# A change to a kernel

A Trainium2 kernel in Tile for eight cores. Each change is traced through the code before it is run; then its result is given, and at the end why.

## The inputs

From the reference program:

~~~python
kernel_name = 'mk_adj_preln_d2_adj_r2_e0e623'
~~~

The reference program's inputs, by name, type and shape, before any split over the cores:

~~~text
x: bfloat16 [3327, 256]
adj: bfloat16 [3327, 3327]
L0_gnn_W_sa: bfloat16 [256, 256]
L0_gnn_a_sa: bfloat16 [1, 512]
L0_gnn_W_gcnb: bfloat16 [256, 256]
L0_gnn_b_gcnb: bfloat16 [256]
L0_gnn_Wa: bfloat16 [1, 512]
L0_gnn_ba: bfloat16 [1]
L0_gnn_Wb: bfloat16 [1, 512]
L0_gnn_bb: bfloat16 [1]
L1_gnn_weight: bfloat16 [256, 256]
L1_gnn_bias: bfloat16 [256]
L1_gnn_node_w: bfloat16 [256, 1]
L1_gnn_edge_w: bfloat16 [256, 256]
~~~

## The kernel

This version passes the check below.

~~~python
import concourse.bass as bass
from concourse import mybir
from concourse.masks import make_identity
BF = mybir.dt.bfloat16
F32 = mybir.dt.float32
ACT = mybir.ActivationFunctionType
ALU = mybir.AluOpType
AX = mybir.AxisListType
N = 3327
RL = 416
SL = 3328
BIG = 9.0e15
EPS = 1e-5
NR = [128, 128, 128, 32]
OFF = [0, 128, 256, 384]
def input_shard_spec():
    return {}
def kernel(tc, ins, outs):
    nc = tc.nc
    x, adj, out = ins["x"], ins["adj"], outs[0]
    W_sa, a_sa = ins["L0_gnn_W_sa"], ins["L0_gnn_a_sa"]
    W_g, b_g = ins["L0_gnn_W_gcnb"], ins["L0_gnn_b_gcnb"]
    Wa, ba, Wb, bb = ins["L0_gnn_Wa"], ins["L0_gnn_ba"], ins["L0_gnn_Wb"], ins["L0_gnn_bb"]
    W1, b1 = ins["L1_gnn_weight"], ins["L1_gnn_bias"]
    nw, Ew = ins["L1_gnn_node_w"], ins["L1_gnn_edge_w"]
    G = [list(range(8))]
    MM = nc.tensor.matmul
    V, A, P = nc.vector, nc.scalar, nc.gpsimd
    pid = nc.partition_id()
    base = nc.snap(pid * RL)
    with (
        tc.sbuf_pool(name="cst", bufs=1) as cst,
        tc.sbuf_pool(name="wk", bufs=2) as wk,
        tc.psum_pool(name="pb", bufs=2) as pb,
        tc.psum_pool(name="psm", bufs=4) as psm,
    ):
        def big():
            return pb.tile([128, 2, 512], F32, name="big", tag="big")
        def small(shape, dt):
            return psm.tile(shape, dt, name="small", tag="small")
        def sb(shape, dt, name, tag=None):
            return cst.tile(shape, dt, name=name, tag=tag or name)
        ms_scope = tc.manual_schedule(engines={mybir.EngineType.PE, mybir.EngineType.DVE, mybir.EngineType.Activation,
                                               mybir.EngineType.Pool, mybir.EngineType.SP})
        ms_scope.__enter__()
        xl = sb([128, 4, 256], BF, "xl")
        nc.sync.dma_start(out=xl[:, 0:3, :], in_=x[bass.ds(base, 384), :].rearrange("(b q) d -> q b d", b=3))
        qbase = nc.snap(pid * 415 + (pid * 6 + 6) // 7 + 384)
        nc.sync.dma_start(out=xl[0:32, 3, :], in_=x[bass.ds(qbase, 32), :])
        adjb = sb([128, 3, SL], BF, "adjb")
        adjq = sb([128, 832], BF, "adjq")
        def load_adj(b):
            nc.sync.dma_start(out=adjb[:, b, 0:N], in_=adj[bass.ds(base + 128 * b, 128), :])
        def load_adjq():
            for g in range(4):
                n = 832 if g < 3 else 831
                nc.sync.dma_start(out=adjq[32 * g:32 * g + 32, 0:n], in_=adj[bass.ds(qbase, 32), 832 * g:832 * g + n])
        wsx = sb([128, 2, 262], BF, "wsx")
        A.dma_start(out=wsx[:, :, 0:256], in_=W_sa[:, :].rearrange("(a p) k -> p a k", a=2))
        vrow = sb([12, 128], BF, "vrow")
        A.dma_start(out=vrow[8:12, :], in_=a_sa[0, :].rearrange("(r k) -> r k", k=128))
        A.dma_start(out=vrow[0:4, :], in_=Wa[0, :].rearrange("(r k) -> r k", k=128))
        A.dma_start(out=vrow[4:8, :], in_=Wb[0, :].rearrange("(r k) -> r k", k=128))
        wgx = sb([128, 2, 258], BF, "wgx")
        nc.sync.dma_start(out=wgx[:, :, 0:256], in_=W_g[:, :].rearrange("(a p) k -> p a k", a=2))
        load_adj(0)
        load_adj(1)
        bgr = sb([1, 258], BF, "bgr")
        ew = sb([128, 2, 256], BF, "ew")
        w1x = sb([128, 2, 258], BF, "w1x")
        b1b = sb([128, 256], BF, "b1b")
        def late_loads(src):
            V.tensor_copy(adjb[0:1, 2, 0:1], src)
            load_adj(2)
            load_adjq()
            nc.sync.dma_start(out=ew[:], in_=Ew[:, :].rearrange("(a p) k -> p a k", a=2))
            nc.sync.dma_start(out=w1x[:, :, 0:256], in_=W1[:, :].rearrange("(a p) k -> p a k", a=2))
            nc.sync.dma_start(out=w1x[:, :, 256:257], in_=nw[:, :].rearrange("(a p) o -> p a o", a=2))
            nc.sync.dma_start(out=b1b[:], in_=b1[:].unsqueeze(0).to_broadcast([128, 256]))
        sra = sb([128, 26], F32, "sra")
        ga = sb([128, 26, 258], BF, "ga")
        hda = sb([128, 26, 258], BF, "hda")
        h1Ta = sb([128, 24, 2, 128], BF, "h1Ta")
        h1Tq = sb([128, 8, 2, 32], BF, "h1Tq")
        supa = sb([128, 26, 258], BF, "supa")
        lga = sb([128, 26], F32, "lga")
        fin = sb([128, 24, 256], BF, "fin")
        finq = sb([32, 8, 256], BF, "finq")
        cc_scope = tc.collective(replica_groups=G, sems=24, shared_outs=[
            sra[:], ga[:], hda[:], h1Ta[:], h1Tq[:], supa[:, :, 0:256], lga[:], fin[:], finq[:]])
        cc = cc_scope.__enter__()
        free_sems = list(cc.sems)
        nhalf = sb([128, 4], F32, "nhalf")
        V.memset(nhalf[:], -0.5)
        scr = sb([128, 1], F32, "scr")
        A.activation(scr[:], nhalf[:, 0:1], ACT.Exp)
        ident = sb([128, 128], BF, "ident")
        make_identity(nc, ident[:])
        ones = sb([128, 512], BF, "ones")
        V.memset(ones[:], 1.0)
        V.memset(supa[:, :, 256:258], 1.0)
        onesf = sb([128, 128], F32, "onesf")
        V.memset(onesf[:], 1.0)
        identf = sb([128, 128], F32, "identf")
        V.tensor_copy(identf[:], ident[:])
        sel4 = sb([128, 32], F32, "sel4")
        V.tensor_reduce(sel4[:], ident[:].rearrange("p (g i) -> p i g", g=4), axis=AX.X, op=ALU.add)
        dupm = sb([128, 1], F32, "dupm")
        V.tensor_scalar(dupm[:], identf[:, 112:113], -1.0e30, None, op0=ALU.mult)
        pr = sb([128, 4, 6], F32, "pr")
        V.memset(pr[:], 0.0)
        lgl = sb([128, 4], F32, "lgl")
        V.memset(lgl[:], 0.0)
        P.dma_start(out=bgr[:, 0:256], in_=b_g[:].unsqueeze(0))
        P.dma_start(out=bgr[:, 256:257], in_=ba[:].unsqueeze(0))
        P.dma_start(out=bgr[:, 257:258], in_=bb[:].unsqueeze(0))
        def warm(n):
            jk = small([128, 512], F32)
            for i in range(n):
                MM(jk[:], lhsT=ones[:, 0:128], rhs=ones[:], start=True, stop=True)
        def send(pairs):
            s = free_sems.pop(0)
            inc = 0
            for dst, src, pat, sizes in pairs:
                inc += cc.remote_dma_broadcast_einops(dst, src, remote_sem=s, repeat=pat, **({"sizes": sizes} if sizes else {}))
            cc.wait_inc(s, inc, acquire=[d for d, _, _, _ in pairs])
        def send_rows(dst, src, b, w):
            if b < 3:
                send([(dst[:, 8 * b:8 * b + 8, 0:w], src[:, b, 0:w], "R q d -> S q R d", None)])
            else:
                send([(dst[:, 24:26, 0:w], src[0:32, 3, 0:w], "R (h p) d -> S (R p) h d", {"h": 2})])
        def send_cols(dst, src):
            send([(dst[:, 0:24].rearrange("q (b R) -> q b R", b=3), src[:, 0:3], "R q b -> S q b R", None),
                  (dst[:, 24:26], src[0:32, 3:4], "R (h p) o -> S (R p) (h o)", {"h": 2})])
        def norm_act(src, dst, b, nr, mv, rs):
            V.scalar_tensor_tensor(rs[:nr, 1:2], mv[:nr, 0:1], -1.0, rs[:nr, 0:1], op0=ALU.mult, op1=ALU.mult)
            A.activation(dst[:nr, b, :], src[:nr, b, :], ACT.Relu, bias=rs[:nr, 1:2], scale=rs[:nr, 0:1])
        def norm_dve(src, dst, b, nr, mv, rs):
            y = wk.tile([128, 256], BF, name="y", tag="y", bufs=2)
            V.tensor_scalar(y[:nr], src[:nr, b, :], mv[:nr, 0:1], rs[:nr, 0:1], op0=ALU.subtract, op1=ALU.mult)
            V.tensor_scalar(dst[:nr, b, :], y[:nr], 0.0, None, op0=ALU.max)
        h0l = sb([128, 4, 256], BF, "h0l")
        h0T = sb([128, 2, RL], BF, "h0T")
        ss = sb([128, 4, 2], F32, "ss")
        nsr = sb([128, 4], F32, "nsr")
        DC = sb([128, 4, 2], F32, "DC")
        gl = sb([128, 4, 258], BF, "gl")
        hdl = sb([128, 4, 258], BF, "hdl")
        vcol = sb([128, 12], BF, "vcol")
        wsT = sb([128, 2, 256], BF, "wsT")
        urep = sb([128, 2, 2, 128], BF, "urep")
        warm(4)
        tw = small([128, 2, 2, 128], BF)
        for kc in range(2):
            for a in range(2):
                nc.tensor.transpose(tw[:, kc, a, :], wsx[:, a, 128 * kc:128 * kc + 128], ident[:])
        A.copy(wsT[:], tw[:].rearrange("p k a d -> p k (a d)"))
        warm(2)
        vt = small([128, 12], BF)
        nc.tensor.transpose(vt[:], vrow[:], ident[0:12, 0:12])
        warm(2)
        mv0 = sb([128, 4, 2], F32, "mv0")
        rs0 = sb([128, 4, 2], F32, "rs0")
        s0 = sb([128, 4, 6], F32, "s0")
        def bn(b):
            V.bn_stats(s0[:NR[b], b, :], xl[:NR[b], b, :])
        def ag(b):
            V.bn_aggr(mv0[:NR[b], b, :], s0[:NR[b], b, :])
        def ep(b):
            V.tensor_scalar(rs0[:NR[b], b, 1:2], mv0[:NR[b], b, 1:2], EPS, None, op0=ALU.add)
            P.tensor_tensor(rs0[:NR[b], b, 0:1], rs0[:NR[b], b, 1:2], nhalf[:NR[b], 0:1], op=ALU.pow)
        bn(0)
        bn(1)
        ag(0)
        bn(2)
        ep(0)
        ag(1)
        bn(3)
        ep(1)
        ag(2)
        V.tensor_copy(vcol[:], vt[:])
        ep(2)
        ag(3)
        norm_act(xl, h0l, 0, 128, mv0[:, 0, :], rs0[:, 0, :])
        ep(3)
        up = small([128, 2, 2], F32)
        for a in range(2):
            for kc in range(2):
                MM(up[:, a, :], lhsT=wsT[:, kc, 128 * a:128 * a + 128],
                   rhs=vcol[:, 8:12].rearrange("p (s k) -> p k s", k=2)[:, kc, :], start=(kc == 0), stop=(kc == 1))
        warm(4)
        norm_dve(xl, h0l, 1, 128, mv0[:, 1, :], rs0[:, 1, :])
        def turn_h0(b, eng):
            o, nr = OFF[b], NR[b]
            tp = small([128, 2, 128], BF)
            for a in range(2):
                nc.tensor.transpose(tp[:, a, :nr], h0l[:nr, b, 128 * a:128 * a + 128], ident[:nr, :nr])
            (V.tensor_copy if eng is V else A.copy)(h0T[:, :, o:o + nr], tp[:, :, :nr])
        turn_h0(0, A)
        uv = wsx[:, :, 256:260].rearrange("p a (s t) -> p a s t", t=2)
        V.tensor_copy(uv[:, :, :, 0], up[:])
        vv = vcol[:, 0:8].rearrange("p (w i a) -> p a i w", w=2, i=2)
        norm_act(xl, h0l, 2, 128, mv0[:, 2, :], rs0[:, 2, :])
        V.tensor_tensor(uv[:, :, :, 1], up[:], uv[:, :, :, 0], op=ALU.subtract)
        V.tensor_copy(wsx[:, :, 260:262], vv[:, :, 1, :])
        V.tensor_copy(wgx[:, :, 256:258], vv[:, :, 0, :])
        turn_h0(1, V)
        norm_dve(xl, h0l, 3, 32, mv0[:, 3, :], rs0[:, 3, :])
        P.tensor_copy(urep[:], wsx[:, :, 256:258].unsqueeze(3).to_broadcast([128, 2, 2, 128]))
        p1, p2 = {}, {}
        def project(b, w):
            o, nr = OFF[b], NR[b]
            t, n, p = ((wsx, 262, p1), (wgx, 258, p2))[w]
            for a in range(2):
                MM(p[b][:nr, 0:n], lhsT=h0T[:, a, o:o + nr], rhs=t[:, a, :], start=(a == 0), stop=(a == 1))
        for b in range(2):
            pp = big()
            p1[b], p2[b] = pp[:, 0, :], pp[:, 1, :]
        project(0, 0)
        project(1, 0)
        turn_h0(2, A)
        turn_h0(3, V)
        p1[2] = small([128, 512], F32)
        p1[3] = small([128, 512], F32)
        project(2, 0)
        project(3, 0)
        project(0, 1)
        project(1, 1)
        for b in range(4):
            V.tensor_copy(pr[:NR[b], b, :], p1[b][:NR[b], 256:262])
        prv = pr[:, :, 0:4].rearrange("p b (s t) -> p b s t", t=2)
        V.tensor_tensor(ss[:], prv[:, :, :, 0], prv[:, :, :, 1], op=ALU.add)
        V.tensor_scalar(nsr[:], ss[:, :, 1], -0.99, None, op0=ALU.mult)
        send_cols(sra, nsr)
        A.activation(DC[:], ss[:], ACT.Exp, scale=-0.01)
        def hd(b, eng):
            nr = NR[b]
            if eng is V:
                V.tensor_scalar(hdl[:nr, b, 0:256], p1[b][:nr, 0:256], DC[:nr, b, 1:2], None, op0=ALU.mult)
            else:
                A.activation(hdl[:nr, b, 0:256], p1[b][:nr, 0:256], ACT.Copy, scale=DC[:nr, b, 1:2])
        def g_out(b, eng):
            (V.tensor_copy if eng is V else A.copy)(gl[:NR[b], b, :], p2[b][:NR[b], 0:258])
            send_rows(ga, gl, b, 258)
        g_out(0, V)
        hd(0, A)
        g_out(1, A)
        slp = small([128, RL], F32)
        for k in range(4):
            MM(slp[:], lhsT=urep[:, k % 2, k // 2, :], rhs=h0T[:, k % 2, :], start=(k == 0), stop=(k == 3))
        slb = sb([128, RL], F32, "slb")
        A.copy(slb[:], slp[:])
        adjT = sb([128, 26, RL], BF, "adjT")
        qc = sb([128, 3, 256], BF, "qc")
        def evac(eng, dst, src):
            (V.tensor_copy if eng is V else A.copy)(dst, src)
        def chunk_group(dst, pick, o, n, eng):
            c0 = 8 * n
            w = min(8, 26 - c0)
            tp = small([128, 8, 128], BF)
            for c in range(c0, c0 + w):
                nc.tensor.transpose(tp[:, c - c0, :], pick(c), ident[:])
            evac(eng, dst[:, c0:c0 + w, o:o + 128], tp[:, :w, :])
        def quad_repeat(src, E_):
            qx = wk.tile([128, 2, 4, 32], BF, name="qx", tag="qx")
            E_.tensor_copy(qx[:], src[:, 384:448].rearrange("p (h k) -> p h k", h=2).unsqueeze(2).to_broadcast([128, 2, 4, 32]))
            return qx
        def quad_transposes(dst, src, qx, eng):
            tp = small([128, 8, 128], BF)
            for e in range(2):
                for b in range(3):
                    nc.tensor.transpose(tp[:, 3 * e + b, :], src[:, 448 * e + 128 * b:448 * e + 128 * b + 128], ident[:])
            for h in range(2):
                nc.tensor.transpose(tp[:, 6 + h, :], qx[:, h].rearrange("p g k -> p (g k)"), ident[:])
            for e in range(2):
                evac(eng, dst[:, 0:24, 384:416].rearrange("p (b g e) i -> p e b g i", b=3, e=2)[:, e],
                              tp[:, 3 * e:3 * e + 3, :].rearrange("p b (g i) -> p b g i", g=4))
            for g in range(4):
                V.tensor_copy(dst[32 * g:32 * g + 32, 24:26, 384:416], tp[32 * g:32 * g + 32, 6:8, 32 * g:32 * g + 32])
        def gather_quads(b, E_):
            av = adjb[:, b, 0:2912].rearrange("p (R i) -> p R i", R=7)
            qv = qc[:, b, :].rearrange("p (h R k) -> p h R k", h=2, R=8)
            E_.tensor_copy(qv[:, :, 0:7, :], av[:, :, 384:416].rearrange("p R (h k) -> p h R k", h=2))
            E_.tensor_copy(qv[:, :, 7, :], adjb[:, b, 3295:3327].rearrange("p (h k) -> p h k", h=2))
            E_.memset(qc[:, b, 112:113], 0.0)
        def adj_group(b, n, eng):
            def pick(c):
                if c < 24:
                    o = (c % 8) * RL + 128 * (c // 8)
                    return adjb[:, b, o:o + 128]
                return qc[:, b, 128 * (c - 24):128 * (c - 24) + 128]
            chunk_group(adjT, pick, OFF[b], n, eng)
        def mask_in_place(ap):
            P.tensor_scalar(ap, ap, BIG, -BIG, op0=ALU.mult, op1=ALU.add)
        adjr = sb([128, 832], BF, "adjr")
        def gather_adjq(E_):
            for e in range(2):
                E_.tensor_copy(adjr[:, 448 * e:448 * e + 384], adjq[:, RL * e:RL * e + 384])
            rv = adjr[:, 384:448].rearrange("p (h e k) -> p h e k", h=2, e=2)
            for e in range(2):
                n = 128 if e == 0 else 96
                E_.tensor_copy(rv[:n, :, e, :], adjq[:n, RL * e + 384:RL * e + 416].rearrange("p (h k) -> p h k", h=2))
            E_.tensor_copy(rv[96:128, :, 1, :], adjq[96:128, 799:831].rearrange("p (h k) -> p h k", h=2))
            E_.memset(adjr[96:128, 400:401], 0.0)
        E = sb([128, 26, RL], BF, "E", tag="E")
        def exps(c0, c1):
            for c in range(c0, c1):
                A.activation(E[:, c, :], slb[:], ACT.Exp, bias=sra[:, c:c + 1], scale=-0.99)
        def mins(lo, hi, cs):
            for c0 in cs:
                c1 = min(26, c0 + 4)
                V.tensor_tensor(E[:, c0:c1, lo:hi], E[:, c0:c1, lo:hi], adjT[:, c0:c1, lo:hi], op=ALU.min)
        def rows_agg(acc, lhs, rhs, bs, w, c0=0, c1=26):
            for c in range(c0, c1):
                for n, b in enumerate(bs):
                    MM(acc[n][:, 0:w], lhsT=lhs[:, c, OFF[b]:OFF[b] + 128], rhs=rhs[:, c, 0:w], start=(c == 0), stop=False if w == 258 else (c == 25))
        def quad_agg(lhs, rhs, w):
            qp = small([128, 258], F32)
            for c in range(26):
                g = c % 4
                MM(qp[32 * g:32 * g + 32, 0:w], lhsT=lhs[:, c, 384:416], rhs=rhs[:, c, 0:w], start=(c < 4), stop=(c >= 22),
                   tile_position=(0, 32 * g), skip_group_check=True)
            qs = wk.tile([128, 258], F32, name="qs", tag="qs")
            A.copy(qs[:, 0:w], qp[:, 0:w])
            return qs
        xh = sb([128, 4, 256], F32, "xh")
        t1 = sb([128, 4, 256], F32, "t1")
        cga = sb([128, 4], F32, "cga")
        def gates(b, pt):
            nr = NR[b]
            gt = wk.tile([128, 2], F32, name="gt", tag="gt", bufs=4)
            V.tensor_tensor(gt[:nr], pt[:nr, 256:258], pr[:nr, b, 4:6], op=ALU.add)
            A.activation(gt[:nr], gt[:nr], ACT.Tanh, scale=0.5)
            yield
            V.tensor_scalar(gt[:nr], gt[:nr], 0.5, 0.5, op0=ALU.mult, op1=ALU.add)
            yield
            V.tensor_tensor(cga[:nr, b:b + 1], gt[:nr, 0:1], DC[:nr, b, 0:1], op=ALU.mult)
            if b < 2:
                V.tensor_scalar(t1[:nr, b, :], pt[:nr, 0:256], gt[:nr, 1:2], None, op0=ALU.mult)
            else:
                A.activation(t1[:nr, b, :], pt[:nr, 0:256], ACT.Copy, scale=gt[:nr, 1:2])
            yield
        x1 = sb([128, 4, 256], F32, "x1")
        xb = xh
        h1l = sb([128, 4, 256], BF, "h1l")
        h1T = sb([128, 4, 2, 128], BF, "h1T")
        supl = sb([128, 4, 256], BF, "supl")
        qT = sb([128, 2, RL], BF, "qT")
        Mhl = sb([128, 2, 2, 256], BF, "Mhl")
        def tail(b, px):
            nr = NR[b]
            cs = wk.tile([128, 2], F32, name="cs", tag="cs", bufs=4)
            V.tensor_scalar(cs[:nr, 0:1], px[:nr, 256:257], DC[:nr, b, 0:1], 1e-5, op0=ALU.mult, op1=ALU.add)
            yield
            V.reciprocal(cs[:nr, 0:1], cs[:nr, 0:1])
            yield
            V.tensor_tensor(cs[:nr, 1:2], cs[:nr, 0:1], cga[:nr, b:b + 1], op=ALU.mult)
            yield
            z = t1[:, b, :]
            V.scalar_tensor_tensor(z[:nr], px[:nr, 0:256], cs[:nr, 1:2], t1[:nr, b, :], op0=ALU.mult, op1=ALU.add)
            A.activation(z[:nr], z[:nr], ACT.Tanh, scale=0.5)
            yield
            V.scalar_tensor_tensor(x1[:nr, b, :], z[:nr], 0.5, xh[:nr, b, :], op0=ALU.mult, op1=ALU.add)
            yield
            st = wk.tile([128, 6], F32, name="st", tag="st", bufs=4)
            V.bn_stats(st[:nr], x1[:nr, b, :])
            yield
            mv = wk.tile([128, 2], F32, name="mv", tag="mv", bufs=4)
            V.bn_aggr(mv[:nr], st[:nr])
            yield
            rs = wk.tile([128, 2], F32, name="rs", tag="rs", bufs=4)
            V.tensor_scalar(rs[:nr, 1:2], mv[:nr, 1:2], EPS, None, op0=ALU.add)
            P.tensor_tensor(rs[:nr, 0:1], rs[:nr, 1:2], nhalf[:nr, 0:1], op=ALU.pow)
            yield
            norm_act(x1, h1l, b, nr, mv, rs)
            yield
            tp = small([128, 2, 128], BF)
            for a in range(2):
                nc.tensor.transpose(tp[:, a, :nr], h1l[:nr, b, 128 * a:128 * a + 128], ident[:nr, :nr])
            V.tensor_copy(h1T[:, b, :, :nr], tp[:, :, :nr])
            if b < 3:
                send([(h1Ta[:, 8 * b:8 * b + 8, :, :], h1T[:, b, :, :], "R p a f -> S p R a f", None)])
            else:
                send([(h1Tq[:], h1T[:, 3, :, 0:32], "R p a f -> S p R a f", None)])
            P.tensor_tensor(xb[:nr, b, :], x1[:nr, b, :], b1b[:nr], op=ALU.add)
            yield
        def step(n, *gens):
            for _ in range(n):
                for g in gens:
                    next(g)
        def sup_of(b):
            nr = NR[b]
            sp = small([128, 257], F32)
            for a in range(2):
                MM(sp[:nr, :], lhsT=h1T[:, b, a, :nr], rhs=w1x[:, a, 0:257], start=(a == 0), stop=(a == 1))
            A.copy(supl[:nr, b, :], sp[:nr, 0:256])
            A.copy(lgl[:nr, b:b + 1], sp[:nr, 256:257])
        def sup_send(b):
            send_rows(supa, supl, b, 256)
        def q_of(b, eng):
            nr, o = NR[b], OFF[b]
            qp = small([128, 2, 128], F32)
            for a1 in range(2):
                for k in range(4):
                    MM(qp[:, a1, :nr], lhsT=Mhl[:, k // 2, k % 2, 128 * a1:128 * a1 + 128], rhs=h1T[:, b, k % 2, :nr], start=(k == 0), stop=(k == 3))
            evac(eng, qT[:, :, o:o + nr], qp[:, :, :nr])
        ems = {}
        mxs = {}
        TAG = {0: "ga", 1: "hda", 2: "adjT"}
        def em_of(b):
            if b not in ems:
                full = {0: [128, 26, 129], 1: [128, 26, 129], 2: [128, 26, 208]}[b]
                t = sb(full, F32, "em%d" % b, tag=TAG[b])
                ems[b] = t[:].rearrange("p c k -> p (c k)")
                mxs[b] = wk.tile([128, 7], F32, name="mx", tag="mx", bufs=3)
                V.memset(mxs[b][:], -3.0e38)
            return ems[b]
        def scores_gen(b, kb, halves=True):
            em, mx = em_of(b), mxs[b]
            o = OFF[b]
            ep = big()
            if kb < 3:
                for h in range(2):
                    for a in range(2):
                        MM(ep[:, h, :].rearrange("p (R q) -> p R q", R=4), lhsT=qT[:, a, o:o + 128],
                           rhs=h1Ta[:, 8 * kb + 4 * h:8 * kb + 4 * h + 4, a, :], start=(a == 0), stop=(a == 1))
                yield
                av = adjb[:, b, :].rearrange("p (R i) -> p R i", R=8)[:, :, 128 * kb:128 * kb + 128]
                for h0, h1 in (((0, 1), (1, 2)) if halves else ((0, 2),)):
                    V.tensor_tensor_reduce(
                        em[:, 1024 * kb + 512 * h0:1024 * kb + 512 * h1].rearrange("p (R q) -> p R q", q=128),
                        ep[:, h0:h1, :].rearrange("p h (R q) -> p (h R) q", R=4), av[:, 4 * h0:4 * h1],
                        scale=1.0, scalar=-3.0e38, op0=ALU.add, op1=ALU.max, accum_out=mx[:, 2 * kb + h0:2 * kb + h0 + 1])
                    yield
            else:
                for h in range(2):
                    for a in range(2):
                        MM(ep[:, 0, 128 * h:128 * h + 128].rearrange("p (R k) -> p R k", R=8), lhsT=qT[:, a, o:o + 128],
                           rhs=h1Tq[:, :, a, 16 * h:16 * h + 16], start=(a == 0), stop=(a == 1))
                V.tensor_tensor_reduce(em[:, 3072:3328], ep[:, 0, 0:256], qc[:, b, :],
                                       scale=1.0, scalar=-3.0e38, op0=ALU.add, op1=ALU.max, accum_out=mx[:, 6:7])
        def scores(b, kb):
            for _ in scores_gen(b, kb, False):
                pass
        def neg_max(src, nr):
            nm = wk.tile([128, 1], F32, name="nm", tag="nm", bufs=4)
            V.tensor_scalar(nm[:nr], src, -1.0, 0.5 * BIG, op0=ALU.mult, op1=ALU.min)
            return nm
        pT = None
        ps = {}
        def probs(b):
            m = wk.tile([128, 1], F32, name="m", tag="m", bufs=4)
            V.tensor_reduce(m[:], mxs[b][:], axis=AX.X, op=ALU.max)
            nm = neg_max(m[:], 128)
            p = wk.tile([128, SL], BF, name="p", tag="p")
            for lo, hi in ((0, 1024), (1024, 2048), (2048, 3328)):
                A.activation(p[:, lo:hi], ems[b][:, lo:hi], ACT.Exp, bias=nm[:])
            ps[b] = p
        def turn(b, n, eng):
            chunk_group(pT, lambda c: ps[b][:, 128 * c:128 * c + 128], OFF[b], n, eng)
        emq = sb([128, 832], F32, "emq")
        mxq = sb([128, 2], F32, "mxq")
        pq = sb([128, 832], BF, "pq")
        def quad_scores():
            ep = big()
            for g in range(4):
                r = slice(32 * g, 32 * g + 32)
                kw = dict(tile_position=(0, 32 * g), skip_group_check=True)
                for e in range(2):
                    for a in range(2):
                        MM(ep[r, e, 0:384].rearrange("p (b q) -> p b q", b=3), lhsT=qT[:, a, 384:416],
                           rhs=h1Ta[:, :, a, :].rearrange("p (b R) q -> p b R q", b=3)[:, :, 2 * g + e, :], start=(a == 0), stop=(a == 1), **kw)
                for h in range(2):
                    for a in range(2):
                        MM(ep[r, 0, 384 + 32 * h:416 + 32 * h].rearrange("p (e k) -> p e k", e=2), lhsT=qT[:, a, 384:416],
                           rhs=h1Tq[:, 2 * g:2 * g + 2, a, 16 * h:16 * h + 16], start=(a == 0), stop=(a == 1), **kw)
            for n, (lo, hi) in enumerate(((0, 448), (448, 832))):
                V.tensor_tensor_reduce(emq[:, lo:hi], ep[:, n, 0:hi - lo], adjr[:, lo:hi], scale=1.0, scalar=-3.0e38,
                                       op0=ALU.add, op1=ALU.max, accum_out=mxq[:, n:n + 1])
            m = wk.tile([128, 1], F32, name="m", tag="m", bufs=4)
            V.tensor_reduce(m[:], mxq[:], axis=AX.X, op=ALU.max)
            yield
            mt = small([1, 128], F32)
            nc.tensor.transpose(mt[:], m[:], identf[:])
            mg = wk.tile([1, 32], F32, name="mg", tag="mg")
            V.tensor_reduce(mg[:], mt[:].rearrange("o (g i) -> o i g", g=4), axis=AX.X, op=ALU.max)
            mr = wk.tile([1, 4, 32], F32, name="mr", tag="mr")
            V.tensor_copy(mr[:], mg[:].unsqueeze(1).to_broadcast([1, 4, 32]))
            yield
            mb = small([128, 1], F32)
            MM(mb[:], lhsT=mr[:].rearrange("o g i -> o (g i)"), rhs=onesf[0:1, 0:1], start=True, stop=True)
            nm = neg_max(mb[:], 128)
            yield
            A.activation(pq[:], emq[:], ACT.Exp, bias=nm[:])
            yield
        natz = sb([128, 4], F32, "natz")
        def node_softmax():
            V.tensor_tensor(lga[:, 24:25], lga[:, 24:25], dupm[:], op=ALU.add)
            m = wk.tile([128, 1], F32, name="m", tag="m", bufs=4)
            V.tensor_reduce(m[:], lga[:], axis=AX.X, op=ALU.max)
            yield
            mt = small([1, 128], F32)
            nc.tensor.transpose(mt[:], m[:], identf[:])
            m1 = wk.tile([1, 1], F32, name="m1", tag="m1")
            V.tensor_reduce(m1[:], mt[:], axis=AX.X, op=ALU.max)
            yield
            mb = small([128, 1], F32)
            MM(mb[:], lhsT=onesf[0:1, :], rhs=m1[:], start=True, stop=True)
            nm = wk.tile([128, 1], F32, name="nm", tag="nm", bufs=4)
            V.tensor_scalar(nm[:], mb[:], -1.0, None, op0=ALU.mult)
            yield
            ex = wk.tile([128, 26], F32, name="ex", tag="ex")
            zs = wk.tile([128, 1], F32, name="zs", tag="zs")
            A.activation(ex[:], lga[:], ACT.Exp, bias=nm[:], accum_out=zs[:])
            A.activation(natz[:], lgl[:], ACT.Exp, bias=nm[:])
            yield
            zp = small([128, 1], F32)
            MM(zp[:], lhsT=onesf[:], rhs=zs[:], start=True, stop=True)
            rz = wk.tile([128, 1], F32, name="rz", tag="rz")
            V.reciprocal(rz[:], zp[:])
            V.tensor_scalar(natz[:], natz[:], rz[:], None, op0=ALU.mult)
            yield
        of = sb([128, 4, 256], BF, "of")
        def finish(b, po):
            nr = NR[b]
            f = wk.tile([128, 2], F32, name="f", tag="f", bufs=4)
            V.tensor_scalar(f[:nr, 0:1], po[:nr, 256:257], 1e-30, None, op0=ALU.max)
            V.reciprocal(f[:nr, 0:1], f[:nr, 0:1])
            V.tensor_tensor(f[:nr, 1:2], f[:nr, 0:1], natz[:nr, b:b + 1], op=ALU.mult)
            V.scalar_tensor_tensor(of[:nr, b, :], po[:nr, 0:256], f[:nr, 1:2], xb[:nr, b, :], op0=ALU.mult, op1=ALU.add)
            if b < 3:
                send([(fin[:, 8 * b:8 * b + 8, :], of[:, b, :], "R q d -> S q R d", None)])
                nc.sync.dma_start(out=out[0:2912, :].rearrange("(R i) d -> i R d", R=7)[128 * b:128 * b + 128], in_=fin[:, 8 * b:8 * b + 7, :])
                nc.sync.dma_start(out=out[2912 + 128 * b:2912 + 128 * b + 128, :], in_=fin[:, 8 * b + 7, :])
            else:
                send([(finq[:], of[0:32, 3, :], "R q d -> S q R d", None)])
                nc.sync.dma_start(out=out[0:2912, :].rearrange("(R i) d -> i R d", R=7)[384:416], in_=finq[:, 0:7, :])
                nc.sync.dma_start(out=out[3296:3327, :], in_=finq[1:32, 7, :])
        pos = {}
        def out_agg(b, c0=0, c1=26):
            if b not in pos:
                pos[b] = small([128, 258], F32)
            for c in range(c0, c1):
                MM(pos[b][:, 0:257], lhsT=pT[:, c, OFF[b]:OFF[b] + 128], rhs=supa[:, c, 0:257], start=(c == 0), stop=(c == 25))
        def combine(qs, w):
            cp = small([128, 258], F32)
            MM(cp[0:32, 0:w], lhsT=sel4[:], rhs=qs[:, 0:w], start=True, stop=(w == 257))
            return cp
        def load_m():
            tp = small([128, 2, 2, 128], BF)
            for kc in range(2):
                for a in range(2):
                    nc.tensor.transpose(tp[:, kc, a, :], ew[:, a, 128 * kc:128 * kc + 128], ident[:])
            A.copy(ewT[:], tp[:].rearrange("p k a d -> p k (a d)"))
            yield
            for a in range(2):
                mp = small([128, 256], F32)
                for kc in range(2):
                    MM(mp[:], lhsT=ewT[:, kc, 128 * a:128 * a + 128], rhs=ewT[:, kc, :], start=(kc == 0), stop=(kc == 1))
                A.copy(Mhl[:, 0, a, :], mp[:])
                V.tensor_tensor(Mhl[:, 1, a, :], mp[:], Mhl[:, 0, a, :], op=ALU.subtract)
            yield
        ewT = sb([128, 2, 256], BF, "ewT")
        def masks(b):
            mask_in_place(adjb[:, b, 0:4 * RL])
            mask_in_place(adjb[:, b, 4 * RL:N])
            mask_in_place(qc[:, b, :])
        adj_group(0, 0, V)
        pp = big()
        p2[2], p2[3] = pp[:, 0, :], pp[:, 1, :]
        project(2, 1)
        project(3, 1)
        hd(1, A)
        hd(2, A)
        hd(3, A)
        g_out(2, V)
        g_out(3, A)
        V.tensor_copy(hdl[:, :, 256:258], DC[:, :, 1:2].to_broadcast([128, 4, 2]))
        for b in range(4):
            send_rows(hda, hdl, b, 258)
        adj_group(1, 0, V)
        adj_group(0, 1, V)
        adj_group(1, 1, V)
        exps(0, 16)
        tacc = big()
        tac = [tacc[:, 0, :], tacc[:, 1, :]]
        rows_agg(tac, adjT, ga, (0, 1), 258, 0, 8)
        adj_group(0, 2, V)
        adj_group(1, 2, V)
        gather_quads(0, V)
        gather_quads(1, V)
        rows_agg(tac, adjT, ga, (0, 1), 258, 8, 16)
        adj_group(0, 3, V)
        adj_group(1, 3, V)
        late_loads(E[0:1, 6, 0:1])
        exps(16, 26)
        rows_agg(tac, adjT, ga, (0, 1), 258, 16, 26)
        for n in range(2):
            MM(tacc[:, n, 0:258], lhsT=ones[0:1, 0:128], rhs=bgr[:], start=False, stop=True)
        for b in range(4):
            P.tensor_scalar(xh[:NR[b], b, :], xl[:NR[b], b, :], 1.0, 0.5, op0=ALU.mult, op1=ALU.add)
        masks(0)
        masks(1)
        gather_quads(2, P)
        gather_adjq(P)
        qx = quad_repeat(adjr, P)
        mins(0, 256, range(0, 26, 4))
        xacc = big()
        xac = [xacc[:, 0, :], xacc[:, 1, :]]
        rows_agg(xac, E, hda, (0, 1), 257, 0, 16)
        adj_group(2, 0, V)
        adj_group(2, 1, V)
        rows_agg(xac, E, hda, (0, 1), 257, 16, 18)
        g0, g1 = gates(0, tac[0]), gates(1, tac[1])
        step(1, g0, g1)
        quad_transposes(adjT, adjr, qx, V)
        adj_group(2, 3, V)
        step(2, g0, g1)
        rows_agg(xac, E, hda, (0, 1), 257, 18, 22)
        adj_group(2, 2, A)
        lm = load_m()
        next(lm)
        rows_agg(xac, E, hda, (0, 1), 257, 22, 26)
        mq = iter(range(0, 26, 4))
        def more_mins(n):
            mins(256, 416, [c for _, c in zip(range(n), mq)])
        more_mins(3)
        masks(2)
        mask_in_place(adjr[:])
        t0, t1_ = tail(0, xac[0]), tail(1, xac[1])
        step(4, t0, t1_)
        more_mins(1)
        ta2 = small([128, 258], F32)
        rows_agg([ta2], adjT, ga, (2,), 258)
        MM(ta2[:, 0:258], lhsT=ones[0:1, 0:128], rhs=bgr[:], start=False, stop=True)
        step(4, t0, t1_)
        tq = quad_agg(adjT, ga, 258)
        more_mins(2)
        step(1, t0, t1_)
        more_mins(1)
        next(lm)
        xa2 = small([128, 258], F32)
        rows_agg([xa2], E, hda, (2,), 257, 0, 4)
        step(1, t0, t1_)
        g2 = gates(2, ta2)
        step(1, g2)
        rows_agg([xa2], E, hda, (2,), 257, 4, 10)
        tq = combine(tq, 258)
        MM(tq[0:32, 0:258], lhsT=ones[0:1, 0:32], rhs=bgr[:], start=False, stop=True)
        g3 = gates(3, tq)
        step(1, g3)
        step(2, g2, g3)
        rows_agg([xa2], E, hda, (2,), 257, 10, 26)
        t2 = tail(2, xa2)
        xq = quad_agg(E, hda, 257)
        step(4, t2)
        q_of(0, A)
        xq = combine(xq, 257)
        q_of(1, A)
        tl = tail(3, xq)
        step(1, tl)
        step(1, t2)
        step(1, tl)
        step(1, t2)
        step(1, tl)
        step(2, t2)
        step(1, tl)
        step(1, t2)
        step(2, tl)
        pT = sb([128, 26, RL], BF, "pT", tag="E")
        sup_of(0)
        sup_of(1)
        sg = scores_gen(0, 0)
        step(1, sg)
        step(1, t2)
        step(2, tl)
        sup_send(0)
        step(1, sg)
        step(1, tl)
        step(1, sg)
        step(1, tl)
        sup_send(1)
        scores(0, 1)
        q_of(2, A)
        scores(1, 0)
        q_of(3, A)
        sup_of(2)
        sup_of(3)
        sup_send(2)
        sup_send(3)
        send_cols(lga, lgl)
        scores(0, 3)
        scores(0, 2)
        probs(0)
        scores(1, 1)
        scores(1, 3)
        scores(1, 2)
        probs(1)
        turn(0, 0, V)
        scores(2, 0)
        turn(0, 1, V)
        scores(2, 1)
        turn(0, 2, V)
        turn(0, 3, V)
        scores(2, 3)
        out_agg(0, 0, 8)
        scores(2, 2)
        probs(2)
        nsm = node_softmax()
        next(nsm)
        qg = quad_scores()
        next(qg)
        out_agg(0, 8, 16)
        next(nsm)
        next(qg)
        turn(1, 0, V)
        next(nsm)
        next(nsm)
        out_agg(0, 16, 26)
        next(qg)
        next(nsm)
        next(qg)
        turn(1, 1, V)
        finish(0, pos[0])
        turn(1, 2, V)
        turn(1, 3, V)
        out_agg(1, 0, 13)
        turn(2, 0, V)
        turn(2, 1, V)
        out_agg(1, 13, 26)
        turn(2, 2, V)
        turn(2, 3, V)
        finish(1, pos[1])
        qx = quad_repeat(pq, V)
        out_agg(2, 0, 13)
        quad_transposes(pT, pq, qx, A)
        out_agg(2, 13, 26)
        finish(2, pos[2])
        finish(3, combine(quad_agg(pT, supa, 257), 257))
        cc_scope.__exit__(None, None, None)
        ms_scope.__exit__(None, None, None)
~~~

## The check

Each version is built for the chip and then run in the instruction-level simulator with its race detector on. The run must end, and the outputs must be finite and agree with the reference within bounds. A version can fail by a data race, a semaphore race, a deadlock, NaN or inf, wrong values, a read of memory that it has not written, or a refusal by the build. The simulator fills memory that was never written with NaN and refuses most reads of bytes that still belong to an earlier tile. Tile gives a tile its slot at its first write; tiles of one tag take their slots in the order in which the code first writes them, while other ready work may be reordered; a deadlock over slots is found when the kernel is built.

## Change 1, to the kernel above

~~~diff
--- before.py
+++ after.py
@@ -61,19 +61,19 @@
         A.dma_start(out=vrow[8:12, :], in_=a_sa[0, :].rearrange("(r k) -> r k", k=128))
         A.dma_start(out=vrow[0:4, :], in_=Wa[0, :].rearrange("(r k) -> r k", k=128))
         A.dma_start(out=vrow[4:8, :], in_=Wb[0, :].rearrange("(r k) -> r k", k=128))
+        ew = sb([128, 2, 256], BF, "ew")
+        A.dma_start(out=ew[:], in_=Ew[:, :].rearrange("(a p) k -> p a k", a=2))
         wgx = sb([128, 2, 258], BF, "wgx")
         nc.sync.dma_start(out=wgx[:, :, 0:256], in_=W_g[:, :].rearrange("(a p) k -> p a k", a=2))
         load_adj(0)
         load_adj(1)
         bgr = sb([1, 258], BF, "bgr")
-        ew = sb([128, 2, 256], BF, "ew")
         w1x = sb([128, 2, 258], BF, "w1x")
         b1b = sb([128, 256], BF, "b1b")
         def late_loads(src):
             V.tensor_copy(adjb[0:1, 2, 0:1], src)
             load_adj(2)
             load_adjq()
-            nc.sync.dma_start(out=ew[:], in_=Ew[:, :].rearrange("(a p) k -> p a k", a=2))
             nc.sync.dma_start(out=w1x[:, :, 0:256], in_=W1[:, :].rearrange("(a p) k -> p a k", a=2))
             nc.sync.dma_start(out=w1x[:, :, 256:257], in_=nw[:, :].rearrange("(a p) o -> p a o", a=2))
             nc.sync.dma_start(out=b1b[:], in_=b1[:].unsqueeze(0).to_broadcast([128, 256]))
@@ -149,6 +149,24 @@
         vcol = sb([128, 12], BF, "vcol")
         wsT = sb([128, 2, 256], BF, "wsT")
         urep = sb([128, 2, 2, 128], BF, "urep")
+        ewT = sb([128, 2, 256], BF, "ewT")
+        Mhl = sb([128, 2, 2, 256], BF, "Mhl")
+        def load_m():
+            tp = small([128, 2, 2, 128], BF)
+            for kc in range(2):
+                for a in range(2):
+                    nc.tensor.transpose(tp[:, kc, a, :], ew[:, a, 128 * kc:128 * kc + 128], ident[:])
+            A.copy(ewT[:], tp[:].rearrange("p k a d -> p k (a d)"))
+            yield
+            mp = small([128, 2, 256], F32)
+            for a in range(2):
+                for kc in range(2):
+                    MM(mp[:, a, :], lhsT=ewT[:, kc, 128 * a:128 * a + 128], rhs=ewT[:, kc, :], start=(kc == 0), stop=(kc == 1))
+            yield
+            A.copy(Mhl[:, 0], mp[:])
+            yield
+            V.tensor_tensor(Mhl[:, 1], mp[:], Mhl[:, 0], op=ALU.subtract)
+            yield
         warm(4)
         tw = small([128, 2, 2, 128], BF)
         for kc in range(2):
@@ -158,7 +176,9 @@
         warm(2)
         vt = small([128, 12], BF)
         nc.tensor.transpose(vt[:], vrow[:], ident[0:12, 0:12])
-        warm(2)
+        lm = load_m()
+        next(lm)
+        warm(1)
         mv0 = sb([128, 4, 2], F32, "mv0")
         rs0 = sb([128, 4, 2], F32, "rs0")
         s0 = sb([128, 4, 6], F32, "s0")
@@ -188,7 +208,8 @@
             for kc in range(2):
                 MM(up[:, a, :], lhsT=wsT[:, kc, 128 * a:128 * a + 128],
                    rhs=vcol[:, 8:12].rearrange("p (s k) -> p k s", k=2)[:, kc, :], start=(kc == 0), stop=(kc == 1))
-        warm(4)
+        next(lm)
+        warm(2)
         norm_dve(xl, h0l, 1, 128, mv0[:, 1, :], rs0[:, 1, :])
         def turn_h0(b, eng):
             o, nr = OFF[b], NR[b]
@@ -216,23 +237,29 @@
         for b in range(2):
             pp = big()
             p1[b], p2[b] = pp[:, 0, :], pp[:, 1, :]
+        def keep(b):
+            V.tensor_copy(pr[:NR[b], b, :], p1[b][:NR[b], 256:262])
         project(0, 0)
         project(1, 0)
         turn_h0(2, A)
         turn_h0(3, V)
+        keep(0)
+        keep(1)
+        next(lm)
         p1[2] = small([128, 512], F32)
         p1[3] = small([128, 512], F32)
         project(2, 0)
         project(3, 0)
+        keep(2)
+        keep(3)
         project(0, 1)
         project(1, 1)
-        for b in range(4):
-            V.tensor_copy(pr[:NR[b], b, :], p1[b][:NR[b], 256:262])
         prv = pr[:, :, 0:4].rearrange("p b (s t) -> p b s t", t=2)
         V.tensor_tensor(ss[:], prv[:, :, :, 0], prv[:, :, :, 1], op=ALU.add)
         V.tensor_scalar(nsr[:], ss[:, :, 1], -0.99, None, op0=ALU.mult)
         send_cols(sra, nsr)
         A.activation(DC[:], ss[:], ACT.Exp, scale=-0.01)
+        next(lm)
         def hd(b, eng):
             nr = NR[b]
             if eng is V:
@@ -346,7 +373,6 @@
         h1T = sb([128, 4, 2, 128], BF, "h1T")
         supl = sb([128, 4, 256], BF, "supl")
         qT = sb([128, 2, RL], BF, "qT")
-        Mhl = sb([128, 2, 2, 256], BF, "Mhl")
         def tail(b, px):
             nr = NR[b]
             cs = wk.tile([128, 2], F32, name="cs", tag="cs", bufs=4)
@@ -546,21 +572,6 @@
             cp = small([128, 258], F32)
             MM(cp[0:32, 0:w], lhsT=sel4[:], rhs=qs[:, 0:w], start=True, stop=(w == 257))
             return cp
-        def load_m():
-            tp = small([128, 2, 2, 128], BF)
-            for kc in range(2):
-                for a in range(2):
-                    nc.tensor.transpose(tp[:, kc, a, :], ew[:, a, 128 * kc:128 * kc + 128], ident[:])
-            A.copy(ewT[:], tp[:].rearrange("p k a d -> p k (a d)"))
-            yield
-            for a in range(2):
-                mp = small([128, 256], F32)
-                for kc in range(2):
-                    MM(mp[:], lhsT=ewT[:, kc, 128 * a:128 * a + 128], rhs=ewT[:, kc, :], start=(kc == 0), stop=(kc == 1))
-                A.copy(Mhl[:, 0, a, :], mp[:])
-                V.tensor_tensor(Mhl[:, 1, a, :], mp[:], Mhl[:, 0, a, :], op=ALU.subtract)
-            yield
-        ewT = sb([128, 2, 256], BF, "ewT")
         def masks(b):
             mask_in_place(adjb[:, b, 0:4 * RL])
             mask_in_place(adjb[:, b, 4 * RL:N])
@@ -618,8 +629,6 @@
         step(2, g0, g1)
         rows_agg(xac, E, hda, (0, 1), 257, 18, 22)
         adj_group(2, 2, A)
-        lm = load_m()
-        next(lm)
         rows_agg(xac, E, hda, (0, 1), 257, 22, 26)
         mq = iter(range(0, 26, 4))
         def more_mins(n):
@@ -638,7 +647,6 @@
         more_mins(2)
         step(1, t0, t1_)
         more_mins(1)
-        next(lm)
         xa2 = small([128, 258], F32)
         rows_agg([xa2], E, hda, (2,), 257, 0, 4)
         step(1, t0, t1_)
@@ -658,69 +666,70 @@
         xq = combine(xq, 257)
         q_of(1, A)
         tl = tail(3, xq)
+        step(1, t2)
         step(1, tl)
         step(1, t2)
         step(1, tl)
         step(1, t2)
         step(1, tl)
-        step(2, t2)
+        step(1, t2)
         step(1, tl)
-        step(1, t2)
-        step(2, tl)
         pT = sb([128, 26, RL], BF, "pT", tag="E")
         sup_of(0)
-        sup_of(1)
         sg = scores_gen(0, 0)
         step(1, sg)
         step(1, t2)
         step(2, tl)
+        sup_of(1)
         sup_send(0)
+        sg2 = scores_gen(0, 1)
+        step(1, sg2)
         step(1, sg)
         step(1, tl)
         step(1, sg)
+        q_of(2, A)
         step(1, tl)
         sup_send(1)
-        scores(0, 1)
-        q_of(2, A)
+        step(2, sg2)
         scores(1, 0)
         q_of(3, A)
+        scores(0, 2)
+        scores(0, 3)
+        probs(0)
+        scores(1, 1)
         sup_of(2)
         sup_of(3)
+        send_cols(lga, lgl)
         sup_send(2)
         sup_send(3)
-        send_cols(lga, lgl)
-        scores(0, 3)
-        scores(0, 2)
-        probs(0)
-        scores(1, 1)
         scores(1, 3)
         scores(1, 2)
         probs(1)
+        nsm = node_softmax()
+        next(nsm)
         turn(0, 0, V)
         scores(2, 0)
+        next(nsm)
         turn(0, 1, V)
         scores(2, 1)
+        next(nsm)
         turn(0, 2, V)
         turn(0, 3, V)
+        next(nsm)
+        out_agg(0, 0, 8)
         scores(2, 3)
-        out_agg(0, 0, 8)
+        next(nsm)
         scores(2, 2)
         probs(2)
-        nsm = node_softmax()
-        next(nsm)
+        out_agg(0, 8, 20)
         qg = quad_scores()
         next(qg)
-        out_agg(0, 8, 16)
-        next(nsm)
-        next(qg)
         turn(1, 0, V)
-        next(nsm)
-        next(nsm)
-        out_agg(0, 16, 26)
-        next(qg)
-        next(nsm)
         next(qg)
         turn(1, 1, V)
+        out_agg(0, 20, 26)
+        next(qg)
+        next(qg)
         finish(0, pos[0])
         turn(1, 2, V)
         turn(1, 3, V)
~~~

### Trace

1. Hunks, in order.
- `ew` is allocated earlier and its load moves from `late_loads` to the ACT queue.
- `ewT`, `Mhl` and `load_m` move up. `load_m` now uses one `mp` of [128, 2, 256] F32 and has four stages.
- `warm(2)` becomes `next(lm)` plus `warm(1)`; `warm(4)` becomes `next(lm)` plus `warm(2)`.
- The `pr` copies become `keep(b)`, interleaved with the projections; two more `next(lm)` follow.
- The old `Mhl`, `load_m` and `ewT` lines and the two late `next(lm)` calls go.
- The end section reorders `step`, `sup_of`, `scores`, `q_of`, sends, `node_softmax`, `quad_scores` and `out_agg`. Tags touched include `small`, `big`, `ga`, `hda`, `adjT`, `E`.

2. Does `ew` have its bytes before the first read? `A.dma_start(out=ew[:], ...)` writes all of [128, 2, 256] before `load_m` is called, and the transposes read that tile under that name. Tile generates the wait. `ident` is made before `warm(4)`. Closed.

3. Is the new `mp` legal? It takes 2 × 256 × 4 = 2048 bytes, exactly one bank. Group a=0 (kc 0, 1) ends before a=1 starts. The start of a=1 clears written-bits over the bank, not data, as the Trainium skill's PSUM page says, and a=0 accumulates no more. `A.copy(Mhl[:, 0], mp[:])` and `V.tensor_tensor(Mhl[:, 1], mp[:], Mhl[:, 0], ...)` have one PSUM input each. Closed.

4. Can the long life of `mp` starve `small` (4 slots)? First writes run: jk, tw, jk, vt, load_m tp, jk, up, mp, jk, tp(h0,0), tp(h0,1), tp(h0,2), tp(h0,3), p1[2], p1[3], slp. `mp` is read at the third `next(lm)` (ACT) and the fourth (DVE, after `DC`). Before slp the tiles that outlive their neighbours are mp, p1[2] and p1[3], three slots, and each tp is read directly by ACT or DVE. A strict rotation would put tp(h0,2) on the slot of mp. But slots come from a free pool: in the passing code `pos[0]` is held while more than four later `small` tiles are written before `finish(0, pos[0])`, which a rotation could not do. The fourth `next(lm)` precedes slp, so mp is gone by then. No cycle shows.

5. Are the `keep` copies ordered? `keep(0)` and `keep(1)` follow `project(0, 0)` and `project(1, 0)`; `keep(2)` and `keep(3)` follow theirs. `ss` reads `pr` after all four. `project(0, 1)` writes the other half of the `big` tile, another bank than p1. Closed.

6. Does `load_m` get all its stages? Four `next(lm)` calls remain: after vt, after up, after `keep(1)`, after `DC`. They run transposes, matmuls, copy, subtract. `Mhl` is complete before `q_of(0, A)`. Closed.

7. Next the `step` counts of `tail`. Its stages by yield are: 1 cs, 2 reciprocal, 3 product, 4 z and Tanh, 5 x1, 6 bn_stats, 7 bn_aggr, 8 rs, 9 `norm_act`, 10 transposes, copy to `h1T[:, b]`, send, and the `xb` add. The count is confirmed by t0 and t1_: 4 + 4 + 1 + 1 = 10.

8. Old t2: 4, then 1, 1, 2, 1 (total 9), then 1 after `step(1, sg)`: 10. Old tl: 1, 1, 1, 1, 2 (total 6), then 2, 1, 1: 10. So the passing code completes both.

9. New t2: `step(4, t2)` gives 4. After `tl = tail(3, xq)` come `step(1, t2)` four times, interleaved with `step(1, tl)`: 5, 6, 7, 8. The hunk drops `step(2, t2)` for `step(1, t2)` and removes the later `step(1, t2)`. After `step(1, sg)` there is one more: 9. No later line steps t2, so stage 10 never executes for b=2.

10. New tl: four single steps give 4; the removed `step(2, tl)` is not replaced; then `step(2, tl)` gives 6, `step(1, tl)` 7, `step(1, tl)` 8. So stages 9 and 10 never execute for b=3. Is there a line elsewhere that finishes them? The rest of the diff adds only `next(nsm)`, `next(qg)`, `out_agg`, `scores` and sends; the unchanged end has `turn`, `finish` and `combine`. None resumes t2 or tl.

11. What is then read? `h1T` is one tile whose only writer is `V.tensor_copy(h1T[:, b, :, :nr], tp[:, :, :nr])` in stage 10. b=0 and b=1 were written by t0 and t1_. `h1T[:, 2]` and `h1T[:, 3]` have no writer. `q_of(2, A)` issues `MM(qp[:, a1, :nr], lhsT=Mhl[...], rhs=h1T[:, b, k % 2, :nr], ...)` with b=2 and nr=128, reading never-written SBUF. Its tag is its own name, so no earlier tile's data lies there. `q_of(3, A)` reads `h1T[:, 3, ..., :32]` likewise, and `sup_of(2)` and `sup_of(3)` read them as `lhsT`.

12. Received buffers too: the sends into `h1Ta[:, 16:24]` and `h1Tq` never happen on any core, since all run the same code. `scores(0, 2)` reads `h1Ta[:, 16:24]` and `scores(0, 3)` reads `h1Tq`, both never written. Missing sends leave no wait behind, because `cc.wait_inc` sits in the same `send` call; no hang follows from the printed lines.

13. Remaining places. `sg` and `sg2` hold two `big` slots, and `scores(1, 0)` needs a third after both `sg` halves were read; `sg` is stepped three times before it. `sg2` gets 1 + 2 stages, so no exhausted generator. `nsm` is advanced five times for five yields, `qg` four times for four. `node_softmax` begins after `send_cols(lga, lgl)`, and `natz` is finished before `finish(0, pos[0])`. `pos[0]` shares `small` with short tiles only. These hold.

14. Which fault comes first? The unwritten read at `q_of(2, A)` is certain on every schedule, and no earlier fault or build cycle was found. The simulator's fill would make the product NaN, which would spread through `qT` and the scores into outputs, so NaN is the neighbouring label. The cause met first is the read itself. Forecast: the version fails by a read of never-written memory, `h1T[:, 2]`, because t2 stops one stage short and tl two.

Verdict before the run: it reads memory that it has not written, or goes out of bounds (chance of passing: 3 in 100).

### Result

The version read memory that it had not written, or went out of bounds.

~~~text
concourse.bass_interp.WorkerFailure: Worker process crashed during simulation: 1 (exit code 1), 3 (exit code 1), 7 (exit code 1), 8 (exit code 1)
Worker 1 raised RuntimeError: Attempt to read data for sbuf tensor h1T_407 (id: 62) accessed memory that's uninitialized
(The other workers' errors are in this exception's `raised`, and on stderr.)
~~~

## Trying a fix

Steps 9 to 11 found it: the message's `h1T_407`, read uninitialized, is the tile whose blocks 2 and 3 go unwritten. A repair must supply one stage to `t2` before `q_of(2, A)` and two to `tl` before `q_of(3, A)`; the place before `pT` serves both.

~~~diff
--- before.py
+++ after.py
@@ -675,4 +675,6 @@
         step(1, t2)
         step(1, tl)
+        step(1, t2)
+        step(2, tl)
         pT = sb([128, 26, RL], BF, "pT", tag="E")
         sup_of(0)
~~~

`t2` reaches 9 before `pT` and 10 after `step(1, sg)`; `tl` reaches 6, then 8, 9 and 10, the last ahead of `q_of(3, A)`. All blocks of `h1T`, both sends and both `xb` adds then exist, and no generator runs past its ten yields. The extra tiles of `small` are short-lived. The remaining risk is a slot cycle from the added stages, or a race in the reordered end that the first fault hid; the counts show none. Chance of passing: 91 in 100.

The patched version passed the check.

The pass confirms that the unwritten read is gone and that no second failure followed in the simulator; the patched version was not run on a chip. The patch cures the fault: the missing stages now execute. It restores two removed lines, while the rest of the reordering stays. The lines after `step(1, sg)`, before `sup_of(1)`, are another place to mend. The moved `load_m` was not tested alone.

## Why change 1 failed

A generator body runs only as far as it is stepped; a stage never reached emits no instructions. The rule comes from the code, and the checker refuses the read that results. Before the change both tails of blocks 2 and 3 received all ten steps ahead of their readers. The fault is real on a chip too, because the program holds no instruction that writes those bytes.

The trace in hindsight. Steps 9 to 11 decided it: they count the stages and then find the reader. Two statements are false. Step 4, "Before slp the tiles that outlive their neighbours are mp, p1[2] and p1[3]", leaves out `vt` and `up`: `vt` is read by the `vcol` copy after the next two `small` tiles are written, and `up` is read by the two `uv` lines after `mp`, `jk` and the tile of `turn_h0(0, A)` are written. Both have their last read, in code order, before `p1[2]` is written, so the three long tiles just before `slp` stand. Step 10, "The rest of the diff adds only `next(nsm)`, `next(qg)`, `out_agg`, `scores` and sends": the same hunk also adds, among others, `probs(0)`, `step(2, sg2)` and `nsm = node_softmax()`; none resumes `t2` or `tl`, so the count stands. The unwritten receive buffers of step 12 share the cause; with ten stages the patched version makes those sends. Its pass also bears out the conclusions of step 4 on `small` and of step 13 on `big`. The NaN spread in step 14 was not seen, because the run stopped at the read.

To carry over. When a change reorders `step` calls on generators, add up the steps each generator gets against its yields, and compare the total reached before each consumer with the stage that writes what it reads.
